# A change to a kernel

A Trainium2 kernel in raw Bass. Each change is traced through the code before it is run; then its result is given, and at the end why.

## The inputs

From the reference program:

~~~python
kernel_name = 'mk_xattn_ffn_d1_seqx_r8_e41e6f'
_drawn_inputs = setup_inputs
def setup_inputs(seed: int=0):
    np.random.seed(seed)
    _w = jnp.asarray
    def _rec_inputs():
        import jax
        import jax.numpy as jnp
        _rk = jax.random.key(seed)
        x = 7.22e-05 + 1 * jax.random.normal(jax.random.fold_in(_rk, 1), (32, 64, 256), jnp.float32)
        _lenS = 64 - jax.random.randint(jax.random.fold_in(_rk, 7), (32,), 0, max(1, 64 // 4) + 1, jnp.int32)
        _lenS2 = 64 - jax.random.randint(jax.random.fold_in(_rk, 8), (32,), 0, max(1, 64 // 4) + 1, jnp.int32)
        _ctx_2048P = jax.random.normal(jax.random.fold_in(_rk, 11), (32, 16, 256), jnp.float32)
        _ctx_2048c = jax.random.dirichlet(jax.random.fold_in(_rk, 511), 0.3 * jnp.ones((16,), jnp.float32), (32, 64))
        _ctx_2048t = jnp.einsum('bsk,bkd->bsd', _ctx_2048c, _ctx_2048P)
        _ctx_2048t = _ctx_2048t * jax.lax.rsqrt(jnp.mean(jnp.square(_ctx_2048t)) + 1e-12) * 0.953939
        ctx_2048 = 4.13588e-05 + 0.999923 * (_ctx_2048t + 0.3 * jax.random.normal(jax.random.fold_in(_rk, 611), (32, 64, 256), jnp.float32))
        return (x, ctx_2048)
    x, ctx_2048 = _rec_inputs()
    def _L0_xattn_setup():
        import jax, jax.numpy as jnp
        import numpy as np
        N_HEAD = 8
        key = jax.random.key(seed)
        k1, k2, k3 = jax.random.split(key, 3)
        b, d, m = (4, 128, 256)
        c, n = (128, 256)
        q = jax.random.normal(k1, (b, d, m), dtype=jnp.float32)
        k = jax.random.normal(k2, (d // d * b, d, n), dtype=jnp.float32).reshape(b, d, n)
        v = jax.random.normal(k3, (b, c, n), dtype=jnp.float32)
        return {'q': q, 'k': k, 'v': v}
    _L0_xattn_all = _L0_xattn_setup()
    _L0_xattn_in = {k: v for k, v in _L0_xattn_all.items() if k in ()}
    del _L0_xattn_all
    def _L0_ffn_setup():
        import jax, jax.numpy as jnp
        import numpy as np
        NUM_EXPERTS = 8
        TOP_K = 2
        EMB = 256
        MLP = 512
        B, S = (4, 128)
        key = jax.random.key(seed)
        ks = jax.random.split(key, 5)
        scale_x = 1.0
        return {'x': jax.random.normal(ks[0], (B, S, EMB), dtype=jnp.float32), 'gate_kernel': jax.random.normal(ks[1], (EMB, NUM_EXPERTS), dtype=jnp.float32) / np.sqrt(EMB), 'w0_kernel': jax.random.normal(ks[2], (NUM_EXPERTS, EMB, MLP), dtype=jnp.float32) / np.sqrt(EMB), 'w1_kernel': jax.random.normal(ks[3], (NUM_EXPERTS, EMB, MLP), dtype=jnp.float32) / np.sqrt(EMB), 'wo_kernel': jax.random.normal(ks[4], (NUM_EXPERTS, MLP, EMB), dtype=jnp.float32) / np.sqrt(MLP)}
    _L0_ffn_all = _L0_ffn_setup()
    _L0_ffn_in = {k: v for k, v in _L0_ffn_all.items() if k in ('gate_kernel', 'w0_kernel', 'w1_kernel', 'wo_kernel')}
    del _L0_ffn_all
    return {'x': x, 'ctx_2048': ctx_2048, 'L0_ffn_gate_kernel': _L0_ffn_in['gate_kernel'], 'L0_ffn_w0_kernel': _L0_ffn_in['w0_kernel'], 'L0_ffn_w1_kernel': _L0_ffn_in['w1_kernel'], 'L0_ffn_wo_kernel': _L0_ffn_in['wo_kernel']}
def setup_inputs(seed=0):
    import zlib
    import numpy as np
    out = dict(_drawn_inputs(seed))
    spreads = {}
    factors = {}
    for name, (base, spread) in spreads.items():
        noise = np.random.default_rng([zlib.crc32(name.encode()), seed]).standard_normal(out[name].shape)
        drawn = base * np.exp(spread * noise) if base else spread * noise
        out[name] = jnp.asarray(drawn.astype(out[name].dtype))
    for name, factor in factors.items():
        out[name] = (out[name] * factor).astype(out[name].dtype)
    return out
~~~

## The kernel

This version passes the check below. Parts that the changes do not touch are left out, as marked.

~~~python
import concourse.bass as bass
from concourse import mybir
from contextlib import ExitStack
def xattn_ffn_kernel(nc, x, ctx_in, gate_w, w0, w1, wo, out):
    f32 = mybir.dt.float32
    f16 = mybir.dt.float16
    bf16 = mybir.dt.bfloat16
    i32 = mybir.dt.int32
    u32 = mybir.dt.uint32
    ALU = mybir.AluOpType
    ACT = mybir.ActivationFunctionType
    AX = mybir.AxisListType
    P = 128
    B, S, M = x.shape
    HD = 8
    T = B * S // P
    ST = T // 2
    G = P // HD
    PAIRS = G // 2
    EPS = 1e-5
    SCALE = float(HD) ** -0.5
    QPARTS, KPARTS = 2, 3
    HR = QPARTS * KPARTS * HD
    MXP = 2
    ROWS = HR + MXP
    IMG = 64 + HR
    MXSCALE = 2.0 ** 14
    LEAD = 16
    TURN = 2
    STEPS = T * PAIRS
    PTN = 8
    EXPS = 3
    BW = 64
    SLOT_OF_Q = (1, 3, 2, 0)
    WINDOW = ((9, 36), (45, 63), (18, 45), (0, 9))
    E, _, F = w0.shape
    TOPK = 2
    KC, FC = M // P, F // P
    NT = B * S * TOPK // P + E - 1
    PAY = 3
    WSCALE = 2.0 ** 12
    W_LOADS = 3 * E
    UNITS = ST + 1
    unit_tiles = [(2 * m, 2 * m + 1) for m in range(ST - 2)] + [(T - 2,), (T - 4, T - 3), (T - 1,)]
    rows_at = {(2 * m + 5, 1): m for m in range(ST - 3)}
    logits_at = {(2 * m + 5, 3): m for m in range(ST - 3)}
    rows_at[T - 2, 5] = ST - 3
    logits_at[T - 2, 7] = ST - 3
    tile_order = [t for tiles in unit_tiles for t in tiles]
    top_before = [2 * sum(len(tiles) for tiles in unit_tiles[:n]) for n in range(UNITS)]
    slots = {}
    for g in range(ST):
        slots["v", g] = len(slots)
    for P_ in range(-LEAD, STEPS):
        t, p = P_ // PAIRS, P_ % PAIRS
        if P_ >= 0:
            slots["exp", P_, 0] = len(slots)
            slots["exp", P_, 1] = len(slots)
        if p == TURN and 0 <= t + 1 < T:
            slots["max", t + 1] = len(slots)
        if (t, p) in rows_at:
            slots["rows", rows_at[t, p]] = len(slots)
        if (t, p) in logits_at:
            slots["logits", logits_at[t, p]] = len(slots)
    for n in range(ST - 2, UNITS):
        slots["rows", n] = len(slots)
        slots["logits", n] = len(slots)
    ctx = ExitStack()
    with ctx:
        def sb(name, shape, dt=f32):
            return ctx.enter_context(nc.sbuf_tensor(name, shape, dt))
        def sem(name):
            return ctx.enter_context(nc.semaphore(name))
        def tile_of(a, t):
            rows = a.rearrange("b r m -> (b r) m")[P * t:P * t + P]
            return rows.rearrange("(p hd) m -> hd p m", p=PAIRS)
        x_rows = x.rearrange("(s u c) r m -> s (c r) u m", u=2, c=2)
        q_img = nc.dram_tensor("q_img", [3, IMG, PAIRS * 2 * M], f16).ap()
        k_img = nc.dram_tensor("k_img", [3, IMG, PAIRS * 2 * M], bf16).ap()
        acc = nc.dram_tensor("acc", [ST, P, 2, 2 * M], f32).ap()
        rden = nc.dram_tensor("rden", [ST, G, 2 * M], f32).ap()
        xacc = out.rearrange("b r m -> (b r) m")
        ROW0 = 1
        xrow = nc.dram_tensor("xrow", [ROW0 + B * S, M], f32).ap()
        xacc_rows = xacc.rearrange("(s u p) m -> s p u m", u=2, p=P)
        xrow_rows = xrow[ROW0:ROW0 + B * S].rearrange("(s u p) m -> s p u m", u=2, p=P)
        q_sb = sb("q_sb", [P, T, M])
# ... lines 88 to 90 left out
        c_sb = wo_sb[:, 0:T, :]
# ... lines 92 to 105 left out
        normed = sb("normed", [P, 2, M])
        qpart = sb("qpart", [P, QPARTS, 2, M], f16)
        kpart = sb("kpart", [P, KPARTS, 2, M], bf16)
        Q = [sb(f"Q{i}", [P, PAIRS, 2, M], f16) for i in range(3)]
        K = [sb(f"K{i}", [P, PAIRS, 2, M], bf16) for i in range(3)]
# ... lines 111 to 152 left out
        x_last, x2_last, inv_last, normed_last = (last[:, i] for i in range(4))
# ... lines 154 to 187 left out
        max_ps = [ctx.enter_context(nc.psum_tensor(f"max_ps{i}", [P, 2, 2, M], f32)) for i in range(2)]
        ring_ps = [ctx.enter_context(nc.psum_tensor(f"ring_ps{i}", [P, 2, M], f32)) for i in range(EXPS)]
        pv_ps = ctx.enter_context(nc.psum_tensor("pv_ps", [P, 2, M], f32))
        y_ps = [pv_ps, ring_ps[2]]
        x_in = [sem(f"x_in{i}") for i in range(ST)]
        c_in = [sem(f"c_in{i}") for i in range(ST)]
# ... lines 194 to 203 left out
        nbias_done = sem("nbias_done")
# ... lines 205 to 212 left out
        qk_in = [sem(f"qk_in{i}") for i in range(3)]
# ... lines 214 to 227 left out
        prod_done = sem("prod_done")
        x2_done = sem("x2_done")
        x2_out = sem("x2_out")
        unperm_fill = sem("unperm_fill")
        unperm_full = sem("unperm_full")
        xl_in = sem("xl_in")
        x2l_done = sem("x2l_done")
        x2l_out = sem("x2l_out")
        x2g_out = sem("x2g_out")
        veps3_done = sem("veps3_done")
        rstd3_done = sem("rstd3_done")
        ln3_done = sem("ln3_done")
        onehot_done = sem("onehot_done")
        pay_done = sem("pay_done")
        pool_told = sem("pool_told")
        w_in = sem("w_in")
        gate_in = sem("gate_in")
        pool_waited = sem("pool_waited")
        zero_out = sem("zero_out")
        ln2 = sem("ln2")
        ln2_done = sem("ln2_done")
        row_out = sem("row_out")
# ... lines 250 to 282 left out
        def bank(key):
            return ring_ps[slots[key] % EXPS]
        def vblock(t, nt, j, q):
            a, b = WINDOW[q]
            return vT[:, (2 * t + nt) * 4 + j, a:b]
        def cols(a, t, n=1):
            return a[:, bass.ds(t, n), :]
        def flat(a):
            return a.rearrange("p u m -> p (u m)")
        class Slots:
            def __init__(self, i, c):
                self.i, self.c, self.t, self.par = i, c, 2 * i + c, c % 2
                self.upto = i + c // 2 + 1
                self.peeled = isinstance(i, int)
            def at(self, d):
                return Slots(self.i, self.c + d)
            def has(self, d):
                return not self.peeled or 0 <= self.t + d < NT
        def first_of(s):
            return isinstance(s, int)
        def run_slots(engine, step):
            for c in range(3):
                step(Slots(0, c))
            with engine.Fori(0, (NT - 5) // 2) as i:
                for c in (3, 4):
                    step(Slots(i, c))
            for c in range(NT - 2, NT + 1):
                step(Slots(0, c))
        @block.sync
        def _(sp):
            def store_stack(g, k_too=True):
                if g >= 3:
                    sp.wait_ge(qk_in[g % 3], g // 3 * 64)
                for img, part, split in ((k_img, kpart, k_split), (q_img, qpart, q_split))[not k_too:]:
                    sp.wait_ge(split, g + 1)
                    for h in range(2):
                        half = slice(64 * h, 64 * h + 64)
                        for a in range(QPARTS):
                            r = 64 * h + HR // 2 * a
                            dst = img[g % 3, r:r + HR // 2].rearrange("(b d) (p n) -> (d p) b n", d=HD, p=PAIRS)
                            if img is k_img:
                                src = part[half].rearrange("r b u m -> r b (u m)")
                            else:
                                src = part[half, a:a + 1].rearrange("r o u m -> r o (u m)").broadcast_to([64, KPARTS, 2 * M])
                            sp.dma_start(dst, src).then_inc(stack_out, 16)
            def load_qk(g):
                if g >= 3:
                    sp.wait_ge(ring_full, slots["exp", PAIRS * (2 * (g - 3) + 2) - 1, 1] + 1)
                else:
                    sp.wait_ge(img_fill, 96)
                sp.wait_ge(stack_out, (g + 1) * 128)
                for i in range(2):
                    pairs = slice(PAIRS // 2 * i, PAIRS // 2 * (i + 1))
                    n = slice(PAIRS * M * i, PAIRS * M * (i + 1))
                    sp.dma_start(K[g % 3][0:IMG, pairs].rearrange("r p u m -> r (p u m)"), k_img[g % 3, :, n]).then_inc(qk_in[g % 3], 16)
                    sp.dma_start(Q[g % 3][0:IMG, pairs].rearrange("r p u m -> r (p u m)"), q_img[g % 3, :, n]).then_inc(qk_in[g % 3], 16)
            def load_max(t):
                sp.wait_ge(ring_read, slots["max", t] + 1)
                for h in range(2):
                    r = 64 * h + HR
                    sp.dma_start(Q[t // 2 % 3][r:r + MXP, :, t % 2, :],
                                 mrow[16 * h:16 * h + 16, t % 2, :]).then_inc(mrow_in[t % 2], 16)
            def store_rows(m):
                sp.wait_ge(ln2_done, m + 1)
                sp.dma_start(xrow_rows[m], normed[:, :, :]).then_inc(row_out, 16)
            def store_last_rows(n):
                i = n - (ST - 2)
                sp.wait_ge(ln3_done, i + 1)
                if i == 1:
                    sp.dma_start(xrow_rows[ST - 2], normed[:, :, :]).then_inc(row_out, 16)
                    sp.dma_start(xacc_rows[ST - 2], x2).then_inc(x2g_out, 16)
                else:
                    u = i // 2
                    sp.dma_start(xrow_rows[ST - 1][:, u, :], normed_last[:, u, :]).then_inc(row_out, 16)
                    sp.dma_start(xacc_rows[ST - 1][:, u, :], x2_last[:, u, :]).then_inc(x2l_out, 16)
            def store_acc(s):
                sp.wait_ge(pv_read, 2 * s + 2)
                sp.dma_start(acc[s].rearrange("r f n -> r (f n)"),
                             pvs.rearrange("p f u m -> p (f u m)")).then_inc(acc_out, 16)
            def load_den(s):
                sp.wait_ge(acc_out, (s + 1) * 16)
                if s > 0:
                    sp.wait_ge(rd_done, s)
                blocks = acc[s].rearrange("(j r) f n -> f r j n", j=4)
                for q in range(4):
                    r = (HD + 1) * q + HD if q < 3 else HD
                    sp.dma_start(den[32 * q:32 * q + 32, :], blocks[q // 3][r]).then_inc(den_in, 16)
            def load_num(s):
                if s > 0:
                    sp.wait_ge(x2_done, s)
                blocks = acc[s].rearrange("(j r) f n -> f j r n", j=4)
                for q in range(4):
                    r = (HD + 1) * q if q < 3 else 0
                    sp.dma_start(num[32 * q:32 * q + 32].rearrange("p u m -> p (u m)"),
                                 blocks[q // 3][:, r:r + HD]).then_inc(num_in, 16)
                sp.dma_start(xn[:, :, :], x_rows[s]).then_inc(num_in, 16)
            def store_rd(s):
                sp.wait_ge(rd_done, s + 1)
                sp.dma_start(rden[s].rearrange("g (c n) -> (g c) n", c=HD), rd[:, :]).then_inc(rd_out, 16)
            def load_rb(s):
                sp.wait_ge(rd_out, (s + 1) * 16)
                if s > 0:
                    sp.wait_ge(x2_done, s)
                sp.dma_start(rb.rearrange("p u m -> p (u m)"),
                             rden[s][:, None, :].broadcast_to([G, HD, 2 * M])).then_inc(num_in, 16)
            for t in range(6):
                sp.dma_start(q_sb[:, t, :], tile_of(x, t)).then_inc(x_in[t // 2], 16)
            store_stack(0, False)
            load_qk(0)
            sp.wait_ge(qk_in[0], 64)
            for t in range(6, T):
                sp.dma_start(q_sb[:, t, :], tile_of(x, t)).then_inc(x_in[t // 2], 16)
            store_stack(1)
            load_qk(1)
            sp.wait_ge(zero_fill, 1)
            sp.dma_start(xrow[ROW0 - 1:ROW0, :], zero[0:1, :]).then_inc(zero_out, 16)
            sp.dma_start(gate_sb[:, :, :], gate_w.rearrange("(k p) e -> p k e", p=P)).then_inc(gate_in, 16)
            load_max(0)
            store_stack(2)
            for t in range(T):
                s, par = t // 2, t % 2
                if par == 0:
                    if t >= 2:
                        store_acc(s - 1)
                    load_max(t + 1)
                    if t >= 2:
                        load_den(s - 1)
                        load_num(s - 1)
                    if s + 2 < ST:
                        load_qk(s + 2)
                    if t == T - 2:
                        sp.wait_ge(ring_full, slots["exp", PAIRS * (T - 4) - 1, 1] + 1)
                        sp.dma_start(x_last, x_rows[ST - 1]).then_inc(xl_in, 16)
                else:
                    if t >= 5:
                        store_rows(s - 2)
                    if t >= 3:
                        store_rd(s - 1)
                    if t + 1 < T:
                        load_max(t + 1)
                    if t >= 3:
                        load_rb(s - 1)
                    if s + 3 < ST:
                        store_stack(s + 3)
            for n in range(ST - 2, UNITS):
                store_last_rows(n)
            sp.wait_ge(x2_out, (ST - 2) * 16)
            sp.wait_ge(x2g_out, 16)
            sp.wait_ge(x2l_out, 32)
            sp.wait_ge(y_out, NT * 16)
        @block.gpsimd
        def _(g):
# ... lines 435 to 441 left out
            def split_k(s):
                k = c_sb[:, 2 * s:2 * s + 2, :]
                g.wait_ge(c_in[s], 32)
                if s > 0:
                    g.wait_ge(stack_out, s * 128)
# ... lines 447 to 453 left out
            def split_q(s):
                q = q_sb[:, 2 * s:2 * s + 2, :]
                g.wait_ge(qna_done, 2 * s)
                g.tensor_copy(qpart[:, 0], q).then_inc(q_chain, 1)
                g.wait_ge(q_chain, s + 1)
                g.tensor_tensor(qpart[:, 1], q, qpart[:, 0], ALU.subtract).then_inc(q_split, 1)
            def residual_sum(s):
                g.wait_ge(num_in, (s + 1) * 96)
                g.tensor_tensor(num[:, :, :], num[:, :, :], rb[:, :, :], ALU.mult).then_inc(prod_done, 1)
                g.wait_ge(prod_done, s + 1)
                if s > 0:
                    g.wait_ge(ln2_done, s)
                    g.wait_ge(x2_out, s * 16)
                g.tensor_tensor(x2, num[:, :, :], xn[:, :, :], ALU.add).then_inc(x2_done, 1)
                g.wait_ge(x2_done, s + 1)
                g.dma_start(xacc_rows[s], x2).then_inc(x2_out, 16)
            def residual_norm(s):
                g.wait_ge(veps2_done, s + 1)
                g.tensor_tensor(rstd2[:, :], veps2[:, :], mhalf[:, 0:2], ALU.pow).then_inc(rstd2_done, 1)
                g.wait_ge(rstd2_done, s + 1)
                if s > 0:
                    g.wait_ge(row_out, s * 16)
                    g.wait_ge(ring_full, slots["rows", s - 1] + 1)
                for u in range(2):
                    last = g.tensor_scalar(normed[:, u, :], x2[:, u, :], mv2[:, u, 0:1], rstd2[:, u:u + 1],
                                           ALU.subtract, ALU.mult)
                last.then_inc(ln2_done, 1)
            def rsqrt(a, b, n):
                g.wait_ge(veps_done, n)
                g.tensor_tensor(rstd[:, a:b], veps[:, a:b], mhalf[:, a:b], ALU.pow).then_inc(rstd_done, 1)
# ... lines 484 to 517 left out
            def load_w0(e):
                g.dma_start(w0_sb[:, KC * e:KC * e + KC, :], w0_view[:, KC * e:KC * e + KC, :]).then_inc(w_in, 16)
            def load_w1(e):
                g.wait_ge(pv_full, 8 * (2 * e + 2))
                g.dma_start(w1_sb[:, KC * e:KC * e + KC, :], w1_view[:, KC * e:KC * e + KC, :]).then_inc(w_in, 16)
            def load_wo(e):
                if e < E // 2:
                    g.wait_ge(k_split, ST)
                    for m in range(ST):
                        g.wait_ge(ring_read, slots["v", m] + 1)
                g.dma_start(wo_sb[:, FC * e:FC * e + FC, :], wo_view[:, FC * e:FC * e + FC, :]).then_inc(w_in, 16)
            for m in (3, 4):
# ... lines 530 to 554 left out
            def rsqrt_last(a, b, n):
                g.wait_ge(veps3_done, n)
                g.tensor_tensor(rstd3[:, a:b], veps3[:, a:b], mhalf[:, a:b], ALU.pow).then_inc(rstd3_done, 1)
# ... lines 558 to 574 left out
            def gather(sl):
                g.wait_ge(gidx_done, sl.t + 1)
                if sl.has(-2):
                    g.wait_ge(x_turned, sl.t - 1)
                g.sem_inc(pool_waited, 1)
                g.indirect_dma_start(gx[sl.par], None, xrow, bass.IndirectOffsetOnAxis(ap=gidx[sl.par][:, 0:1], axis=0)
                                     ).then_inc(gx_in[sl.par], 16)
            def scatter(sl):
                g.wait_ge(y_done, sl.t + 1)
                g.wait_ge(y_out, sl.t * 16)
                g.sem_inc(pool_waited, 1)
                g.indirect_dma_start(xacc, bass.IndirectOffsetOnAxis(ap=sidx[sl.par][:, 0:1], axis=0), y_sb[sl.par],
                                     None, compute_op=ALU.add).then_inc(y_out, 16)
            g.wait_ge(row_out, UNITS * 16)
            g.wait_ge(zero_out, 16)
            gather(Slots(0, 0))
            gather(Slots(0, 1))
            g.wait_ge(x2_out, (ST - 2) * 16)
            g.wait_ge(x2g_out, 16)
            g.wait_ge(x2l_out, 32)
            def experts(sl):
                if sl.has(2):
                    gather(sl.at(2))
                if sl.has(-1):
                    scatter(sl.at(-1))
            run_slots(g, experts)
        @block.scalar
        def _(a):
            def evac_v(g):
                ps = flat(bank(("v", g))).rearrange("p (b x) -> p b x", x=32)
                blocks = vT[:, 16 * g:16 * g + 16]
                first = blocks[:, :, 0:18].rearrange("p b (v w) -> p b v w", v=2)[:, :, :, 0:HD]
                second = blocks[:, :, 28:64].rearrange("p b (v w) -> p b v w", v=2)[:, :, :, HD:2 * HD]
                a.wait_ge(ring_full, slots["v", g] + 1)
                a.activation(first, ps[:, :, 0:16].rearrange("p b (v d) -> p b v d", d=HD), ACT.Copy)
                a.activation(second, ps[:, :, 16:32].rearrange("p b (v d) -> p b v d", d=HD),
                             ACT.Copy).then_inc(ring_read, 1)
            def evac_max(t):
                n = slots["max", t]
                a.wait_ge(ring_full, n + 1)
                if t >= 2:
                    a.wait_ge(mrow_in[t % 2], t // 2 * 32)
                a.activation(mrow[:, t % 2, :], bank(("max", t))[0:2 * MXP * PAIRS, 0, 0:M // 2].bitcast(f16),
                             ACT.Copy).then_inc(ring_read, 1)
            def evac_rows(m):
                w = len(unit_tiles[m]) * M
                a.wait_ge(ring_full, slots["rows", m] + 1)
                a.activation(gT.rearrange("p k t -> p (k t)")[:, 0:w], flat(bank(("rows", m)))[:, 0:w],
                             ACT.Copy).then_inc(ring_read, 1)
            def evac_logits(m):
                a.wait_ge(ring_full, slots["logits", m] + 1)
                if m > 0:
                    a.wait_ge(top_done, m)
                n = len(unit_tiles[m])
                a.activation(lgs[:, 0:n, :], bank(("logits", m))[:, 0:n, 0:E], ACT.Copy).then_inc(ring_read, 1)
            def exp(i, h):
                key = ("exp", i, h)
                if h == 0 and i % 2 == 0 and i >= 4:
                    a.wait_ge(pv_full, 2 * (i // 2 - 2) + 2)
                a.wait_ge(ring_full, slots[key] + 1)
                a.activation(pt[:, (2 * i + h) % PTN, :, :], bank(key)[:, :, :], ACT.Exp, scale=SCALE).then_inc(ring_read, 1)
            def evac_pv(t):
                a.wait_ge(pv_full, 8 * (t + 1))
                if t % 2 == 0 and t >= 2:
                    a.wait_ge(acc_out, t // 2 * 16)
                a.activation(pvs[:, :, t % 2, :], pv_ps[:, :, :], ACT.Copy).then_inc(pv_read, 1)
            def normalise(t):
                a.activation(q_sb[:, t, :], q_sb[:, t, :], ACT.Identity, bias=nbias[:, t:t + 1],
                             scale=rstd[:, t:t + 1]).then_inc(qna_done, 1)
            for t in range(6):
                a.dma_start(c_sb[:, t, :], tile_of(ctx_in, t)).then_inc(c_in[t // 2], 16)
            a.wait_ge(kc_fill, 1)
            for k in range(3):
                for img, fill in ((k_img, kc), (q_img, kc.bitcast(f16))):
                    a.dma_start(img[k, HR:64].rearrange("r (p n) -> (r p) n", p=PAIRS), fill[:, :]).then_inc(img_fill, 16)
            for k in range(3):
                a.dma_start(K[k][IMG:IMG + MXP].rearrange("r p u m -> r (p u m)"), kc[0:16, :]).then_inc(kc_in, 16)
            a.wait_ge(k_split, 1)
            for h in range(2):
                for i in range(QPARTS):
                    r = 64 * h + HR // 2 * i
                    a.dma_start(k_img[0, r:r + HR // 2].rearrange("(b d) (p n) -> (d p) b n", d=HD, p=PAIRS),
                                kpart[64 * h:64 * h + 64].rearrange("r b u m -> r b (u m)")).then_inc(stack_out, 16)
            a.wait_ge(nbias_done, 1)
            for t in range(2, 4):
                normalise(t)
            a.wait_ge(qk_in[0], 64)
            for t in range(6, T):
                a.dma_start(c_sb[:, t, :], tile_of(ctx_in, t)).then_inc(c_in[t // 2], 16)
            a.wait_ge(nbias_done, 2)
            for t in range(4, 6):
                normalise(t)
            a.wait_ge(v_fill, 4)
            for m in range(ST):
                evac_v(m)
            a.wait_ge(nbias_done, 3)
            for t in range(6, T):
                normalise(t)
            evac_max(0)
            for i in range(STEPS):
                t, p = i // PAIRS, i % PAIRS
                exp(i, 0)
                exp(i, 1)
                if p == 1 and t > 0:
                    evac_pv(t - 1)
                if p == TURN and t + 1 < T:
                    evac_max(t + 1)
                if (t, p) in rows_at:
                    evac_rows(rows_at[t, p])
                if (t, p) in logits_at:
                    evac_logits(logits_at[t, p])
            evac_pv(T - 1)
            for m in range(ST - 2, UNITS):
                evac_rows(m)
                evac_logits(m)
            a.wait_ge(gap_done, UNITS)
            a.activation(e2[:, :], gap[:, :], ACT.Exp).then_inc(e2_done, 1)
            def evac_x(sl):
                a.wait_ge(x_turned, sl.t + 1)
                if sl.has(-2):
                    a.wait_ge(h1_full, sl.t - 1)
                a.activation(xT[sl.par], ring_ps[1][:, 0, :], ACT.Copy).then_inc(xT_done, 1)
            def evac_inter(sl):
                a.wait_ge(inter_turned, sl.t + 1)
                if sl.has(-2):
                    a.wait_ge(y_full, sl.t - 1)
                a.activation(interT[sl.par], flat(ring_ps[0]), ACT.Copy).then_inc(interT_done, 1)
            evac_x(Slots(0, 0))
            def experts(sl):
                if sl.has(-1):
                    evac_inter(sl.at(-1))
                if sl.has(0):
                    a.wait_ge(h0_full, sl.t + 1)
                    if sl.has(-2):
                        a.wait_ge(inter_done, sl.t - 1)
                    a.activation(sil[sl.par], flat(max_ps[sl.par][:, 0]), ACT.Silu).then_inc(sil_done, 1)
                if sl.has(1):
                    evac_x(sl.at(1))
            run_slots(a, experts)
        @block.vector
        def _(v):
            ln_count = [0]
            def ln1_stats(a, b):
                for t in range(a, b):
                    if t % 2 == 0:
                        v.wait_ge(x_in[t // 2], 32)
                    v.bn_stats(stats[:, t, :], q_sb[:, t, :]).then_inc(ln, 1)
                ln_count[0] += b - a
                v.wait_ge(ln, ln_count[0])
                for t in range(a, b):
                    v.bn_aggr(mv[:, t, :], stats[:, t, :]).then_inc(ln, 1)
                ln_count[0] += b - a
                v.wait_ge(ln, ln_count[0])
                v.tensor_scalar(veps[:, a:b], mv[:, a:b, 1], EPS, None, ALU.add).then_inc(veps_done, 1)
            def ln1_bias(a, b, n):
                v.wait_ge(rstd_done, n)
                v.scalar_tensor_tensor(nbias[:, a:b], mv[:, a:b, 0], -1.0, rstd[:, a:b],
                                       op0=ALU.mult, op1=ALU.mult).then_inc(nbias_done, 1)
            v.memset(kc[:, :], MXSCALE).then_inc(kc_fill, 1)
            v.memset(zero[:, :], 0.0).then_inc(zero_fill, 1)
# ... lines 735 to 743 left out
            v.wait_ge(qn_done, 2)
            v.tensor_copy(qpart[:, 0], q_sb[:, 0:2, :]).then_inc(q_chain, 1)
            v.wait_ge(q_chain, 1)
            v.tensor_tensor(qpart[:, 1], q_sb[:, 0:2, :], qpart[:, 0], ALU.subtract).then_inc(q_split, 1)
            ln1_stats(2, 4)
            v.memset(pv_ps[:, :, :], 0.0).then_inc(pv_fill, 1)
# ... lines 750 to 752 left out
            def reduce(n):
                t, p = n // PAIRS, n % PAIRS
                v.wait_ge(max_full, n + 1)
                v.tensor_reduce(mx[:, t % 2, :, :, p].rearrange("q mt h -> q h mt"), max_ps[n % 2][:, :, :, :],
                                axis=AX.X, op=ALU.max).then_inc(max_read, 1)
            def parts(t):
                b = t % 2
                v.wait_ge(max_read, PAIRS * (t + 1))
                if t >= 2:
                    v.wait_ge(ring_full, slots["max", t - 2] + 1)
                v.tensor_scalar(mp[:, b, :, :, 0, :], mx[:, b, :, :, :], -1.0 / MXSCALE, None,
                                ALU.mult).then_inc(mp_chain, 1)
                v.wait_ge(mp_chain, t + 1)
                v.scalar_tensor_tensor(mp[:, b, :, :, 1, :], mx[:, b, :, :, :], -1.0 / MXSCALE, mp[:, b, :, :, 0, :],
                                       op0=ALU.mult, op1=ALU.subtract).then_inc(mp_done, 1)
            def rows_stats(m):
                v.wait_ge(x2_done, m + 1)
                for u in range(2):
                    v.bn_stats(stats2[:, u, :], x2[:, u, :]).then_inc(ln2, 1)
                v.wait_ge(ln2, m * 4 + 2)
                if m > 0:
                    v.wait_ge(ln2_done, m)
                for u in range(2):
                    v.bn_aggr(mv2[:, u, :], stats2[:, u, :]).then_inc(ln2, 1)
                v.wait_ge(ln2, m * 4 + 4)
                v.tensor_scalar(veps2[:, :], mv2[:, 0:2, 1], EPS, None, ALU.add).then_inc(veps2_done, 1)
            def choose(m):
                tiles = unit_tiles[m]
                n = len(tiles)
                v.wait_ge(ring_read, slots["logits", m] + 1)
                for u in range(n):
                    v.max(top[:, u, :], lgs[:, u, :]).then_inc(top_chain, 1)
                v.wait_ge(top_chain, top_before[m] + n)
                v.tensor_tensor(gap[:, tiles[0]:tiles[0] + n], top[:, 0:n, 1], top[:, 0:n, 0], ALU.subtract).then_inc(gap_done, 1)
                for u in range(n):
                    v.max_index(topi[:, u, :], top[:, u, :], lgs[:, u, :]).then_inc(top_chain, 1)
                v.wait_ge(top_chain, top_before[m] + 2 * n)
                v.tensor_copy(chosen[:, :, tiles[0]:tiles[0] + n],
                              topi[:, 0:n, 0:TOPK].rearrange("p u k -> p k u")).then_inc(top_done, 1)
            def recip(s):
                v.wait_ge(den_in, (s + 1) * 64)
                if s > 0:
                    v.wait_ge(rd_out, s * 16)
                v.reciprocal(rd[:, :], den[:, :]).then_inc(rd_done, 1)
            for i in range(-LEAD, STEPS - LEAD):
                t, p = i // PAIRS, i % PAIRS
                n = i + LEAD
                reduce(n)
                if n % PAIRS == PAIRS - 1:
                    parts(n // PAIRS)
                if n == 10:
                    ln1_stats(6, T)
                if n == 13:
                    ln1_bias(6, T, 4)
                if t >= 3 and t % 2 == 1 and p == 2:
                    recip((t - 3) // 2)
                if t >= 4 and t % 2 == 0 and p == 4:
                    rows_stats((t - 4) // 2)
                if t >= 5 and t % 2 == 1 and p == 6:
                    choose((t - 5) // 2)
            links = [0]
            def then(op):
                links[0] += 1
                op.then_inc(chain, 1)
                v.wait_ge(chain, links[0])
            def count(m, tiles):
                v.wait_ge(top_done, m + 1)
                a, n = tiles[0], len(tiles)
                then(v.tensor_tensor(A[:, :, a:a + n], chosen[:, :, a:a + n, None].broadcast_to([P, TOPK, n, E]),
                                     iota_e[:, None, None, :].broadcast_to([P, TOPK, n, E]), ALU.is_equal))
                then(v.tensor_tensor(cnt[:, a:a + n], A[:, 0, a:a + n], A[:, 1, a:a + n], ALU.add))
                for t in tiles:
                    at = tile_order.index(t)
                    if at + 1 < T:
                        then(v.tensor_tensor(before_t[:, tile_order[at + 1]], before_t[:, t], cnt[:, t], ALU.add))
                    else:
                        v.tensor_tensor(rowcount[:, :], before_t[:, t], cnt[:, t], ALU.add).then_inc(count_done, 1)
            def residual_last(u):
                v.wait_ge(unperm_full, 2 * u + 1)
                then(v.reciprocal(inv_last[:, u, :], max_ps[u][:, 1, 0, :]))
                v.wait_ge(unperm_full, 2 * u + 2)
                then(v.tensor_tensor(inv_last[:, u, :], max_ps[u][:, 0, 0, :], inv_last[:, u, :], ALU.mult))
                v.wait_ge(xl_in, 16)
                v.tensor_tensor(x2_last[:, u, :], inv_last[:, u, :], x_last[:, u, :], ALU.add).then_inc(x2l_done, 1)
                v.wait_ge(x2l_done, u + 1)
            def stats_last(x, a):
                n = len(x)
                for i in range(n):
                    then(v.bn_stats(stats3[:, a + i, :], x[i]))
                for i in range(n):
                    then(v.bn_aggr(mv3[:, a + i, :], stats3[:, a + i, :]))
                v.tensor_scalar(veps3[:, a:a + n], mv3[:, a:a + n, 1], EPS, None, ALU.add).then_inc(veps3_done, 1)
            def norm_last(out, x, a, n):
                v.wait_ge(rstd3_done, n)
                for i in range(len(x)):
                    last_op = v.tensor_scalar(out[i], x[i], mv3[:, a + i, 0:1], rstd3[:, a + i:a + i + 1],
                                              ALU.subtract, ALU.mult)
                last_op.then_inc(ln3_done, 1)
            rows_stats(ST - 3)
            v.wait_ge(tables, 7)
            v.wait_ge(k_split, ST)
            then(v.memset(before_t[:, 0], 0.0))
            for k in range(TOPK):
                then(v.tensor_copy(pay[:, 0, k, :], token1[:, :]))
            lead_e = E // 2
            for i in range(2):
                then(v.memset(ends[i][:, 0:lead_e], 0.0))
            recip(ST - 2)
            choose(ST - 3)
            count(ST - 3, range(T - 4))
            residual_last(0)
            stats_last([x2_last[:, 0, :]], 2)
            v.wait_ge(num_in, (ST - 1) * 96)
            then(v.tensor_tensor(num[:, :, :], num[:, :, :], rb[:, :, :], ALU.mult))
            v.wait_ge(x2_out, (ST - 2) * 16)
            v.tensor_tensor(x2, num[:, :, :], xn[:, :, :], ALU.add).then_inc(x2_done, 1)
            v.wait_ge(x2_done, ST - 1)
            x2_pair = [x2[:, u, :] for u in range(2)]
            stats_last(x2_pair, 0)
            norm_last([normed_last[:, 0, :]], [x2_last[:, 0, :]], 2, 1)
            v.wait_ge(row_out, (ST - 2) * 16)
            v.wait_ge(ring_full, slots["rows", ST - 3] + 1)
            norm_last([normed[:, u, :] for u in range(2)], x2_pair, 0, 2)
            residual_last(1)
# ... lines 877 to 911 left out
            def where(k):
                return v.tensor_tensor(onehot_t[:, k], slot_f[:, 1, k, :, None].broadcast_to([P, T, NT]),
                                       iota_t[:, None, :].broadcast_to([P, T, NT]), ALU.is_equal)
            def tell(c):
                then(v.tensor_tensor(told[:, c, 0], onehot_t[:, 0], pay[:, c, 0, :, None].broadcast_to([P, T, NT]), ALU.mult))
# ... lines 917 to 952 left out
            def next_gather(sl):
                if sl.has(-2):
                    v.wait_ge(gx_in[sl.par], (sl.upto - 1) * 16)
                v.tensor_scalar(gidx[sl.par][:, :], tok[:, bass.ds(sl.t, 1)], float(ROW0 - 1), None,
                                ALU.add).then_inc(gidx_done, 1)
# ... lines 958 to 987 left out
        def _(pe):
            def scores_max(n):
                t, p = n // PAIRS, n % PAIRS
                g, u = t // 2, t % 2
                if p == 0 and u == 0:
                    pe.wait_ge(qk_in[g % 3], (g // 3 + 1) * 64)
                if n >= 2:
                    pe.wait_ge(max_read, n - 1)
                for mt in range(2):
                    for h in range(2):
                        r = 64 * h
                        last = nc.tensor.matmul(max_ps[n % 2][:, h, mt, :],
                                                lhsT=Q[g % 3][r:r + HR, p, u, mt * P:(mt + 1) * P],
                                                rhs=K[g % 3][r:r + HR, p, u, :], start=True, stop=True)
                last.then_inc(max_full, 1)
            def free_ring(key):
                n = slots[key]
                if n >= EXPS:
                    pe.wait_ge(ring_read, n - EXPS + 1)
            def make_v(g):
                free_ring(("v", g))
                if g == 0:
                    pe.wait_ge(consts, 6)
                pe.wait_ge(c_in[g], 32)
                ps = flat(bank(("v", g)))
                for u in range(2):
                    for nt in range(2):
                        i = 2 * u + nt
                        last = nc.tensor.matmul(ps[:, i * P:(i + 1) * P], lhsT=c_sb[:, 2 * g + u, nt * P:(nt + 1) * P],
                                                rhs=perm[:, :], start=True, stop=True)
                last.then_inc(ring_full, 1)
            def turn_max(t):
                free_ring(("max", t))
                pe.wait_ge(mp_done, t + 1)
                for mt in range(2):
                    last = nc.tensor.transpose(bank(("max", t))[0:2 * MXP * PAIRS, 0, 64 * mt:64 * mt + 64].bitcast(f16),
                                               mp[:, t % 2, mt].rearrange("p h r j -> p (h r j)"), identh[:, :])
                last.then_inc(ring_full, 1)
# ... lines 1026 to 1039 left out
            def unpermute(u):
                if u == 0:
                    pe.wait_ge(unperm_fill, 8)
                    pe.wait_ge(max_read, STEPS)
                pe.wait_ge(pv_read, T - 1 + u)
                for which, to in ((1, 1), (0, 0)):
                    for f, a, b in ((0, 0, 96), (1, 96, P)):
                        last = nc.tensor.matmul(max_ps[u][a:b, to, 0, :], lhsT=unperm[:, which, a:b], rhs=pvs[:, f, u, :],
                                                start=True, stop=True)
                    last.then_inc(unperm_full, 1)
            def logits(m):
                free_ring(("logits", m))
                pe.wait_ge(ring_read, slots["rows", m] + 1)
                if m == 0:
                    pe.wait_ge(gate_in, 16)
                for u in range(len(unit_tiles[m])):
                    for k in range(KC):
                        last = nc.tensor.matmul(bank(("logits", m))[:, u, 0:E], lhsT=gT[:, 2 * u + k, :], rhs=gate_sb[:, k, :],
                                                start=(k == 0), stop=(k == KC - 1))
                last.then_inc(ring_full, 1)
# ... lines 1060 to 1070 left out
                        last = nc.tensor.matmul(bank(("exp", i, h))[:, nt, :],
                                                lhsT=K[g % 3][r:r + ROWS, p, u, nt * P:(nt + 1) * P],
                                                rhs=Q[g % 3][r:r + ROWS, p, u, :], start=True, stop=True)
                        if nt == 1:
                            last.then_inc(ring_full, 1)
            def pv(t, q, nt):
                if nt == 0:
                    pe.wait_ge(ring_read, slots["exp", PAIRS * t + 2 * q + 1, 1] + 1)
                    if q == 0 and t > 0:
                        pe.wait_ge(pv_read, t)
                for j in range(4):
                    lhsT = vblock(t, nt, j, q)
                    rows = WINDOW[q][1] - WINDOW[q][0]
                    last = nc.tensor.matmul(pv_ps[32 * j:32 * j + rows, q // 3, :], lhsT=lhsT,
                                            rhs=pt[:, (4 * q + j) % PTN, nt, :],
                                            start=(nt == 0 and q in (0, 3)), stop=(nt == 1 and q in (2, 3)))
                last.then_inc(pv_full, 1)
            for i in range(-LEAD, STEPS):
                t, p = i // PAIRS, i % PAIRS
                if i >= 0:
                    scores_exp(i)
                if p == TURN and 0 <= t + 1 < T:
                    turn_max(t + 1)
                if i + LEAD < STEPS:
                    scores_max(i + LEAD)
                if 0 <= i + LEAD - 2 < ST:
                    make_v(i + LEAD - 2)
                if i == 0:
                    pe.wait_ge(pv_fill, 1)
                    pe.wait_ge(v_fill, 4)
                if t >= 0 and p >= 2:
                    pv(t, (p - 2) // 2, p % 2)
                if p == 0 and t > 0:
                    pv(t - 1, 3, 0)
                    pv(t - 1, 3, 1)
                if (t, p) in rows_at:
# ... lines 1107 to 1114 left out
            for m in range(ST - 2, UNITS):
                turn_rows(m)
                logits(m)
            pe.wait_ge(ring_read, slots["logits", UNITS - 1] + 1)
            pe.wait_ge(count_done, 1)
            pe.wait_ge(tables, 7)
# ... lines 1121 to 1139 left out
            def turn_x(sl):
                pe.wait_ge(gx_in[sl.par], sl.upto * 16)
                if sl.has(-1):
                    pe.wait_ge(xT_done, sl.t)
                for k in range(KC):
                    last = nc.tensor.transpose(ring_ps[1][:, 0, k * P:(k + 1) * P], gx[sl.par][:, k * P:(k + 1) * P],
                                               ident[:, :])
                last.then_inc(x_turned, 1)
            def turn_inter(sl):
                pe.wait_ge(inter_done, sl.t + 1)
                if sl.has(-1):
                    pe.wait_ge(interT_done, sl.t)
                for k in range(FC):
                    last = nc.tensor.transpose(flat(ring_ps[0])[:, k * P:(k + 1) * P], inter[sl.par][:, k * P:(k + 1) * P],
                                               ident[:, :])
                last.then_inc(inter_turned, 1)
            def expert(sl):
                return pe.value_load(expert_of[0:1, bass.ds(sl.t, 1)])
            def weight(w, e, n, k):
                return w[:, bass.ds(e * n + k, 1), :].rearrange("p o m -> p (o m)")
            def hidden(sl, e):
                pe.wait_ge(xT_done, sl.t + 1)
                if sl.has(-2):
                    pe.wait_ge(inter_done, sl.t - 1)
                for w, bank_of, full in ((w0_sb, 0, h0_full), (w1_sb, 1, h1_full)):
                    for k in range(KC):
                        last = nc.tensor.matmul(flat(max_ps[sl.par][:, bank_of]), lhsT=xT[sl.par][:, k * P:(k + 1) * P],
                                                rhs=weight(w, e, KC, k), start=(k == 0), stop=(k == KC - 1))
                    last.then_inc(full, 1)
            def output(sl, e):
                pe.wait_ge(interT_done, sl.t + 1)
                if sl.has(-2):
                    pe.wait_ge(y_done, sl.t - 1)
                for k in range(FC):
                    last = nc.tensor.matmul(y_ps[sl.par][:, 0, :], lhsT=interT[sl.par][:, k * P:(k + 1) * P],
                                            rhs=weight(wo_sb, e, FC, k), start=(k == 0), stop=(k == FC - 1))
                last.then_inc(y_full, 1)
# ... lines 1177 to 1191 left out
def kernel(**inputs):
# ... lines 1193 to 1199 left out
    for name in names:
        a = _np.ascontiguousarray(inputs[name])
        arrays[f"in_{name}"] = a
        args.append(nc.dram_tensor(f"in_{name}", a.shape, _mybir.dt.from_np(a.dtype), kind="ExternalInput").ap())
    shape = inputs["x"].shape
    args.append(nc.dram_tensor("out", shape, _mybir.dt.float32, kind="ExternalOutput").ap())
# ... lines 1206 to 1209 left out
~~~

## The check

Each version is built for the chip and then run in the instruction-level simulator with its race detector on. The run must end, and the outputs must be finite and agree with the reference within bounds. A version can fail by a data race, a semaphore race, a deadlock, NaN or inf, wrong values, a read of memory that it has not written, or a refusal by the build. The simulator fills memory that was never written with NaN and refuses most reads of bytes that still belong to an earlier tile.

## Change 1, to the kernel above

~~~diff
--- before.py
+++ after.py
@@ -42,22 +42,26 @@
     W_LOADS = 3 * E
     UNITS = ST + 1
     unit_tiles = [(2 * m, 2 * m + 1) for m in range(ST - 2)] + [(T - 2,), (T - 4, T - 3), (T - 1,)]
-    rows_at = {(2 * m + 5, 1): m for m in range(ST - 3)}
-    logits_at = {(2 * m + 5, 3): m for m in range(ST - 3)}
-    rows_at[T - 2, 5] = ST - 3
-    logits_at[T - 2, 7] = ST - 3
+    rows_at = {(2 * m + 5, 6): m for m in range(ST - 3)}
+    logits_at = {(2 * m + 6, 0): m for m in range(ST - 3)}
+    rows_at[T - 1, 1] = ST - 3
+    logits_at[T - 1, 4] = ST - 3
+    V_EARLY = 3
+    v_at = {(2 * g - 4, 5): g for g in range(V_EARLY, ST)}
     tile_order = [t for tiles in unit_tiles for t in tiles]
     top_before = [2 * sum(len(tiles) for tiles in unit_tiles[:n]) for n in range(UNITS)]
     slots = {}
-    for g in range(ST):
+    for g in range(V_EARLY):
         slots["v", g] = len(slots)
-    for P_ in range(-LEAD, STEPS):
-        t, p = P_ // PAIRS, P_ % PAIRS
-        if P_ >= 0:
-            slots["exp", P_, 0] = len(slots)
-            slots["exp", P_, 1] = len(slots)
+    for i in range(-LEAD, STEPS):
+        t, p = i // PAIRS, i % PAIRS
+        if i >= 0:
+            slots["exp", i, 0] = len(slots)
+            slots["exp", i, 1] = len(slots)
         if p == TURN and 0 <= t + 1 < T:
             slots["max", t + 1] = len(slots)
+        if (t, p) in v_at:
+            slots["v", v_at[t, p]] = len(slots)
         if (t, p) in rows_at:
             slots["rows", rows_at[t, p]] = len(slots)
         if (t, p) in logits_at:
@@ -234,6 +238,7 @@
         x2l_done = sem("x2l_done")
         x2l_out = sem("x2l_out")
         x2g_out = sem("x2g_out")
+        rowl_out = sem("rowl_out")
         veps3_done = sem("veps3_done")
         rstd3_done = sem("rstd3_done")
         ln3_done = sem("ln3_done")
@@ -349,11 +354,11 @@
                 i = n - (ST - 2)
                 sp.wait_ge(ln3_done, i + 1)
                 if i == 1:
-                    sp.dma_start(xrow_rows[ST - 2], normed[:, :, :]).then_inc(row_out, 16)
+                    sp.dma_start(xrow_rows[ST - 2], normed[:, :, :]).then_inc(rowl_out, 16)
                     sp.dma_start(xacc_rows[ST - 2], x2).then_inc(x2g_out, 16)
                 else:
                     u = i // 2
-                    sp.dma_start(xrow_rows[ST - 1][:, u, :], normed_last[:, u, :]).then_inc(row_out, 16)
+                    sp.dma_start(xrow_rows[ST - 1][:, u, :], normed_last[:, u, :]).then_inc(rowl_out, 16)
                     sp.dma_start(xacc_rows[ST - 1][:, u, :], x2_last[:, u, :]).then_inc(x2l_out, 16)
             def store_acc(s):
                 sp.wait_ge(pv_read, 2 * s + 2)
@@ -389,39 +394,39 @@
                 sp.dma_start(q_sb[:, t, :], tile_of(x, t)).then_inc(x_in[t // 2], 16)
             store_stack(0, False)
             load_qk(0)
-            sp.wait_ge(qk_in[0], 64)
-            for t in range(6, T):
-                sp.dma_start(q_sb[:, t, :], tile_of(x, t)).then_inc(x_in[t // 2], 16)
-            store_stack(1)
-            load_qk(1)
             sp.wait_ge(zero_fill, 1)
             sp.dma_start(xrow[ROW0 - 1:ROW0, :], zero[0:1, :]).then_inc(zero_out, 16)
             sp.dma_start(gate_sb[:, :, :], gate_w.rearrange("(k p) e -> p k e", p=P)).then_inc(gate_in, 16)
+            store_stack(1)
+            load_qk(1)
+            for t in range(6, 10):
+                sp.dma_start(q_sb[:, t, :], tile_of(x, t)).then_inc(x_in[t // 2], 16)
             load_max(0)
+            for t in range(10, T):
+                sp.dma_start(q_sb[:, t, :], tile_of(x, t)).then_inc(x_in[t // 2], 16)
             store_stack(2)
             for t in range(T):
                 s, par = t // 2, t % 2
                 if par == 0:
+                    load_max(t + 1)
                     if t >= 2:
                         store_acc(s - 1)
-                    load_max(t + 1)
+                    if s + 2 < ST:
+                        load_qk(s + 2)
                     if t >= 2:
                         load_den(s - 1)
                         load_num(s - 1)
-                    if s + 2 < ST:
-                        load_qk(s + 2)
                     if t == T - 2:
                         sp.wait_ge(ring_full, slots["exp", PAIRS * (T - 4) - 1, 1] + 1)
                         sp.dma_start(x_last, x_rows[ST - 1]).then_inc(xl_in, 16)
                 else:
-                    if t >= 5:
-                        store_rows(s - 2)
-                    if t >= 3:
-                        store_rd(s - 1)
                     if t + 1 < T:
                         load_max(t + 1)
                     if t >= 3:
+                        store_rd(s - 1)
                         load_rb(s - 1)
+                    if t >= 5:
+                        store_rows(s - 2)
                     if s + 3 < ST:
                         store_stack(s + 3)
             for n in range(ST - 2, UNITS):
@@ -585,7 +590,8 @@
                 g.sem_inc(pool_waited, 1)
                 g.indirect_dma_start(xacc, bass.IndirectOffsetOnAxis(ap=sidx[sl.par][:, 0:1], axis=0), y_sb[sl.par],
                                      None, compute_op=ALU.add).then_inc(y_out, 16)
-            g.wait_ge(row_out, UNITS * 16)
+            g.wait_ge(row_out, (ST - 2) * 16)
+            g.wait_ge(rowl_out, 48)
             g.wait_ge(zero_out, 16)
             gather(Slots(0, 0))
             gather(Slots(0, 1))
@@ -658,18 +664,15 @@
             a.wait_ge(nbias_done, 1)
             for t in range(2, 4):
                 normalise(t)
-            a.wait_ge(qk_in[0], 64)
-            for t in range(6, T):
-                a.dma_start(c_sb[:, t, :], tile_of(ctx_in, t)).then_inc(c_in[t // 2], 16)
             a.wait_ge(nbias_done, 2)
             for t in range(4, 6):
                 normalise(t)
             a.wait_ge(v_fill, 4)
-            for m in range(ST):
+            for m in range(V_EARLY):
                 evac_v(m)
-            a.wait_ge(nbias_done, 3)
+            a.wait_ge(qk_in[0], 64)
             for t in range(6, T):
-                normalise(t)
+                a.dma_start(c_sb[:, t, :], tile_of(ctx_in, t)).then_inc(c_in[t // 2], 16)
             evac_max(0)
             for i in range(STEPS):
                 t, p = i // PAIRS, i % PAIRS
@@ -679,6 +682,11 @@
                     evac_pv(t - 1)
                 if p == TURN and t + 1 < T:
                     evac_max(t + 1)
+                if (t, p) in v_at:
+                    evac_v(v_at[t, p])
+                if 3 <= i < 3 + T - 6:
+                    a.wait_ge(nbias_done, 3)
+                    normalise(i + 3)
                 if (t, p) in rows_at:
                     evac_rows(rows_at[t, p])
                 if (t, p) in logits_at:
@@ -800,16 +808,16 @@
                 reduce(n)
                 if n % PAIRS == PAIRS - 1:
                     parts(n // PAIRS)
-                if n == 10:
+                if n == LEAD:
                     ln1_stats(6, T)
-                if n == 13:
+                if n == LEAD + 2:
                     ln1_bias(6, T, 4)
                 if t >= 3 and t % 2 == 1 and p == 2:
                     recip((t - 3) // 2)
                 if t >= 4 and t % 2 == 0 and p == 4:
                     rows_stats((t - 4) // 2)
-                if t >= 5 and t % 2 == 1 and p == 6:
-                    choose((t - 5) // 2)
+                if t >= 6 and t % 2 == 0 and p == 2:
+                    choose((t - 6) // 2)
             links = [0]
             def then(op):
                 links[0] += 1
@@ -857,11 +865,13 @@
             lead_e = E // 2
             for i in range(2):
                 then(v.memset(ends[i][:, 0:lead_e], 0.0))
+            choose(ST - 4)
+            count(ST - 4, range(T - 6))
             recip(ST - 2)
-            choose(ST - 3)
-            count(ST - 3, range(T - 4))
             residual_last(0)
             stats_last([x2_last[:, 0, :]], 2)
+            choose(ST - 3)
+            count(ST - 3, unit_tiles[ST - 3])
             v.wait_ge(num_in, (ST - 1) * 96)
             then(v.tensor_tensor(num[:, :, :], num[:, :, :], rb[:, :, :], ALU.mult))
             v.wait_ge(x2_out, (ST - 2) * 16)
@@ -1085,6 +1095,8 @@
                                             rhs=pt[:, (4 * q + j) % PTN, nt, :],
                                             start=(nt == 0 and q in (0, 3)), stop=(nt == 1 and q in (2, 3)))
                 last.then_inc(pv_full, 1)
+            for m in range(V_EARLY):
+                make_v(m)
             for i in range(-LEAD, STEPS):
                 t, p = i // PAIRS, i % PAIRS
                 if i >= 0:
@@ -1093,8 +1105,8 @@
                     turn_max(t + 1)
                 if i + LEAD < STEPS:
                     scores_max(i + LEAD)
-                if 0 <= i + LEAD - 2 < ST:
-                    make_v(i + LEAD - 2)
+                if (t, p) in v_at:
+                    make_v(v_at[t, p])
                 if i == 0:
                     pe.wait_ge(pv_fill, 1)
                     pe.wait_ge(v_fill, 4)
~~~

### Trace

1. The diff in order.
   - Constants: `rows_at` and `logits_at` move to (2m+5,6) and (2m+6,0), and the last pair to (15,1) and (15,4). `V_EARLY = 3` and `v_at` are new, and `slots` is rebuilt.
   - New semaphore `rowl_out`, used by `store_last_rows` and the Pool wait.
   - SP: the `qk_in[0]` wait goes, x loads split at tile 10, gate/zero DMAs move up, and the loop is reordered.
   - ACT: `evac_v` 3..7 and `normalise` 6..15 move into the loop, and the c loads move after `evac_v`.
   - DVE: `ln1_stats(6, T)` goes to n=16 and bias to n=18. `choose` is later and the tail is reordered.
   - PE: `make_v` 0..2 come before the loop, the rest at `v_at`.

2. Sizes: T=16, ST=8, PAIRS=8, STEPS=128. `v_at` is (2,5), (4,5), (6,5), (8,5), (10,5) for g=3..7. Slots: v0..v2 are 0..2, max 0 is 3 (i=-6), exp(0,0) is 4, and so on.

3. Does each engine use the ring in slot order? Within a step the dict goes exp, exp, max, v, rows, logits. PE goes `scores_exp`, `turn_max`, `make_v`, then the rows/logits block. ACT goes exp, exp, `evac_max`, `evac_v`, rows, logits. All three agree, so counts on `ring_full` and `ring_read` still name the right slot. The inside of `scores_exp` and `turn_rows` is partly left out.

4. Is V ready in time? `pv(t, ...)` reads group t//2. v3 is evacuated at (2,5) and first read at t=6; v7 at (10,5) and first read at t=14. `pe.wait_ge(ring_read, slots["exp", ...] + 1)` names a later slot than the v slot, so the read is ordered.

5. c_sb lies over wo_sb. `load_wo` for e<4 waits `ring_read` at `slots["v", m] + 1` for every m, and now m=7 means step (10,5). Memory is safe. Could Pool stall there while others need it? The call site is left out. It already needs `k_split` at 8, whose last split needs `store_stack(6)` from SP t=7. If Pool stalled after `residual_norm(2)`, DVE would halt at (10,4) in `rows_stats(3)`, having done reduce(100). PE at i=85 needs `max_read` 100 for `scores_max(101)`, and so still reaches `make_v(7)`. That placement drains; others cannot be seen.

6. load_w1(e) waits `pv_full` 8*(2e+2), the end of group e's tiles, which is after that group's v was written. Late v groups belong to later experts, so that count still covers its group.

7. Startup cycle? SP: `store_stack(1)` needs split 1, `load_qk(1)` needs `stack_out` 256, then x tiles 6..9, then `load_max(0)` needs `ring_read` 4. ACT reaches `evac_max(0)` after `evac_v` 0..2 and `qk_in[0]` at 64, which `load_qk(0)` supplies. PE makes v0..v2 from c tiles 0..5, loaded at the start of ACT, without needing a free bank, then runs to i=-6, where `mp_done` 1 comes from n=7. x tiles 10..15 then load. DVE meets `ln1_stats(6, T)` only at n=16, after `parts(0)`, so it does not hold back `load_max(0)`. Pool's place for `rsqrt` 4 is left out.

8. ACT waits `nbias_done` 3 at i=3. DVE posts it at n=18, needing `max_full` 19 from PE step i=2. PE at i=2 needs only exps 0..2 and max 1 (`parts(1)`, n=15). No cycle. Trips i=3..12 normalise tiles 6..15, and `split_q(3)` wants `qna_done` 6, met at i=4.

9. Is the removed SP wait on `qk_in[0]` needed? `load_qk` writes Q rows 0..111, which include rows 48 and 49 that `load_max` overwrites. `load_max(0)` waits `ring_read` 4, from ACT, from `turn_max(0)`, from `mp_done`, from `max_full`, and PE issued that score only after `qk_in[0]` at 64. The order holds by that chain. For later g, `load_qk(s+2)` at t=2s precedes `load_max(2s+4)` at t=2s+3, by the same chain.

10. `stack_out` mixing: `store_stack(s+3)` is at odd t, after `load_qk(s+2)` has waited for its own count at even t; `store_stack(2)` comes after `load_qk(1)`. The Trainium skill warns that two DMAs in flight on one semaphore can fill each other's counts; here each total of 128 is waited for before the next batch issues.

11. The SP loop at t=2: `load_max(3)` waits (2,2); `store_acc(0)` needs `pv_read` 2, at (2,1); `load_qk(3)` needs exp 15 and stack 3; then den and num. DVE `recip(0)` at (3,2) needs `den_in` 64, which these lead to. `evac_pv(2)` at (3,1) needs `acc_out` 16. At t=3, `load_max(4)` needs `parts(4)` at n=39 (i=23), before `recip(0)`. Each wait points backward.

12. Rows: `rows_stats(m)` at (2m+4,4), `turn_rows` at (2m+5,6), logits at (2m+6,0), `choose(m)` at (2m+6,2). `evac_logits(m)` wants `top_done` m, from `choose(m-1)` at (2m+4,2). The DVE loop ends at i=111, t=13, so `choose` runs m=0..3 there and 4, 5 in the tail: each once.

13. Tail counts: `count(4, range(10))` covers tiles 0..9 and writes `before_t` for tile 10 through `tile_order`. `count(5, (10, 11))` goes on to tile 14. `top_done` 5 then 6 match.

14. Does moving `choose(5)` past `residual_last(0)` block? Logits 5 needs `ln2_done` 6, from `rows_stats(5)`, earlier on DVE. `evac_logits(5)` needs `top_done` 5, from `choose(4)`, also earlier. `unpermute(0)` needs `pv_read` 15, at (15,1). The x2 overwrite still follows `choose(5)`, whose logits depend on Pool's read of x2 in `residual_norm(5)`.

15. row_out against rowl_out: `store_rows` runs m=0..5, giving 96; the last three stores give `rowl_out` 48. Pool waits for both, and DVE's `row_out` 96 can no longer be met by a `store_last_rows` increment.

16. Moved gate and zero loads: `zero_fill` still precedes the zero store, and `gate_in` is still waited on. gate_sb's placement is left out.

17. Weighing. No fault follows from printed lines. The riskiest new access is the late `make_v` of c_sb against `load_wo`, closed by `g.wait_ge(ring_read, slots["v", m] + 1)`. The remaining risk is a stall in Pool's unseen order. The forecast is a pass.

Verdict before the run: it passes the check (chance of passing: 77 in 100).

### Result

The version passed the check. It also gave the right result on a Trainium2 chip.

## Why change 1 passed

A near version failed with a semaphore race:

~~~text
SemaphoreRace: SP (I-392) increments semaphore 174:row_out from 96 to 112 and is not ordered after DVE (I-2306)'s wait for it >= 96, which can be met by SP (I-390) (incremented it to 96) and also by this update: on hardware the wait may pass after either.
~~~

From that version to this one:

~~~diff
--- before.py
+++ after.py
@@ -239,4 +239,5 @@
         x2l_out = sem("x2l_out")
         x2g_out = sem("x2g_out")
+        rowl_out = sem("rowl_out")
         veps3_done = sem("veps3_done")
         rstd3_done = sem("rstd3_done")
@@ -354,9 +355,9 @@
                 sp.wait_ge(ln3_done, i + 1)
                 if i == 1:
-                    sp.dma_start(xrow_rows[ST - 2], normed[:, :, :]).then_inc(row_out, 16)
+                    sp.dma_start(xrow_rows[ST - 2], normed[:, :, :]).then_inc(rowl_out, 16)
                     sp.dma_start(xacc_rows[ST - 2], x2).then_inc(x2g_out, 16)
                 else:
                     u = i // 2
-                    sp.dma_start(xrow_rows[ST - 1][:, u, :], normed_last[:, u, :]).then_inc(row_out, 16)
+                    sp.dma_start(xrow_rows[ST - 1][:, u, :], normed_last[:, u, :]).then_inc(rowl_out, 16)
                     sp.dma_start(xacc_rows[ST - 1][:, u, :], x2_last[:, u, :]).then_inc(x2l_out, 16)
             def store_acc(s):
@@ -590,5 +591,6 @@
                 g.indirect_dma_start(xacc, bass.IndirectOffsetOnAxis(ap=sidx[sl.par][:, 0:1], axis=0), y_sb[sl.par],
                                      None, compute_op=ALU.add).then_inc(y_out, 16)
-            g.wait_ge(row_out, UNITS * 16)
+            g.wait_ge(row_out, (ST - 2) * 16)
+            g.wait_ge(rowl_out, 48)
             g.wait_ge(zero_out, 16)
             gather(Slots(0, 0))
~~~

The easiest place to break was `normed`. The DVE tail runs `norm_last([normed_last[:, 0, :]], ...)`, which posts `ln3_done` 1, and only then `v.wait_ge(row_out, (ST - 2) * 16)`, which is 96, before it overwrites `normed`. That wait must mean that `store_rows(5)` has finished reading. But `ln3_done` 1 already lets `store_last_rows(6)` issue its store.

In the near version that store also raised `row_out`: the message shows SP I-392 taking it from 96 to 112, unordered with DVE I-2306's wait. By name, I-390 is likely `store_rows(5)`. Here the last three stores raise `rowl_out`, so 96 comes only from the six `store_rows`. Pool waits for 96 plus `rowl_out` 48. The fault is the message's: an increment that the wait did not count could meet it, being ordered neither after the wait nor after the increments that the wait counted.

The kernel before the change shared `row_out` too. Likely protection: SP issued `store_rows(5)` before `load_rb(6)`, and DVE waited `num_in` 672, which includes that load, before `ln3_done` 1. The change moves `store_rows` behind `load_rb`. Issued behind it, `store_rows(5)` is no longer covered by DVE's wait for `num_in` 672. The Trainium skill's DMA page says completion is not FIFO per issuing engine, and that two DMAs in flight on one semaphore can fill each other's counts.

The trace in hindsight. Step 15 decided it: `row_out` 96 "can no longer be met by a store_last_rows increment". It did not say that moving `store_rows` behind `load_rb` in the same change likely made the split necessary, and step 17 ranked `make_v` against `load_wo` as riskiest instead.

Step 8 is false in "PE at i=2 needs only exps 0..2 and max 1": `scores_max(18)` also waits `max_read` 17, and PE had to pass `qk_in[1]` at 64 for n=16. Both come earlier, so the conclusion stands.

Step 6 took the layout of `w1_sb` over `vT` from left-out lines. Steps 3, 5, 7 and 14 also leaned on left-out code. The pass settles their deadlock doubts, including Pool's order around `load_wo`, for this program.

To carry over. When a change moves a DMA later on its queue, recheck each wait on that DMA's semaphore for a later increment that can now meet it, above all where the waiting engine itself has already released the later DMA.
